# A change to a kernel

A Trainium2 kernel in Tile. Each change is traced through the code before it is run; then its result is given, and at the end why.

## The inputs

From the reference program:

~~~python
kernel_name = 'mk_gps_d1_gnn_r8_bff6d9'
~~~

The reference program's inputs, by name, type and shape:

~~~text
x: float32 [384, 1024]
src: int32 [12288]
dst: int32 [12288]
edge_type_5: int32 [12288]
L0_gnn_edge_type_weights: float32 [4]
L0_gnn_wq: float32 [1024, 1024]
L0_gnn_bq: float32 [1024]
L0_gnn_wk: float32 [1024, 1024]
L0_gnn_bk: float32 [1024]
L0_gnn_wv: float32 [1024, 1024]
L0_gnn_bv: float32 [1024]
L0_gnn_wiq: float32 [1024, 1024]
L0_gnn_biq: float32 [1024]
L0_gnn_wik: float32 [1024, 1024]
L0_gnn_bik: float32 [1024]
L0_gnn_wiv: float32 [1024, 1024]
L0_gnn_biv: float32 [1024]
L0_gnn_wo: float32 [1024, 1024]
L0_gnn_bo: float32 [1024]
L0_mix_Wq: float32 [1024, 1024]
L0_mix_bq: float32 [1024]
L0_mix_Wk: float32 [1024, 1024]
L0_mix_bk: float32 [1024]
L0_mix_Wv: float32 [1024, 1024]
L0_mix_bv: float32 [1024]
L0_mix_Wo: float32 [1024, 1024]
L0_mix_bo: float32 [1024]
L0_ffn_base_W: float32 [1024, 1024]
L0_ffn_base_b: float32 [1024]
L0_ffn_disc_mu: float32 [8, 1024]
L0_ffn_disc_sigma: float32 [8, 1024]
L0_ffn_down_W: float32 [8, 1024, 64]
L0_ffn_down_b: float32 [8, 64]
L0_ffn_up_W: float32 [8, 64, 1024]
L0_ffn_up_b: float32 [8, 1024]
L0_ffn_conv_W: float32 [8, 1024, 1024]
L0_ffn_conv_b: float32 [8, 1024]
~~~

## The kernel

This version passes the check below. Lines that stand in the diff are not repeated here, as marked.

~~~python
from contextlib import ExitStack
import numpy as np
import concourse.bass as bass
import concourse.tile as tile
from concourse import mybir
from concourse.masks import make_identity
F32 = mybir.dt.float32
F32R = mybir.dt.float32r
I32 = mybir.dt.int32
AF = mybir.ActivationFunctionType
ALU = mybir.AluOpType
# ... lines 12 to 17 stand in the diff
E = 12288
NC = E // 128
H = 16
NE = 8
R = 64
KC = D // 128
TC = N // 128
WAVE = 4
EPS = 1e-5
NOEDGE = -8e30
MATS = ["mix_q", "mix_k", "mix_v", "mix_o", "wv", "wiv", "wq", "wk", "wiq", "wik", "wo", "base"]
BIAS_COLS = ["mix_bq", "mix_bk", "mix_bv", "bv", "bq", "bk", "biq", "bik", "biv"]
def bcast_rows(ap, offset, n, parts=128):
    return bass.AP(tensor=ap.tensor, offset=ap.offset + offset, ap=[[0, parts], [1, n]])
def gps_layer(tc, A, out):
    nc = tc.nc
    stack = ExitStack()
    stack.enter_context(tc.manual_schedule(engines=ORDERED))
    pool = lambda name, bufs, **kw: stack.enter_context(tc.tile_pool(name=name, bufs=bufs, **kw))
    bc = lambda ap: ap.bitcast(F32)
    main = pool("main", 1)
    wp = pool("wp", 6)
    dram = pool("dram", 1, space=DRAM)
    psA = pool("psA", 2, space=PSUM)
    psS = pool("psS", 2, space=PSUM)
    psT = pool("psT", 2, space=PSUM)
    psO = pool("psO", 2, space=PSUM)
    def bank(p, name):
        return p.tile([128, 512], F32, tag="b", name=name)
    units = []
    for i in range(KC):
        units += [("mix_q", i), ("mix_k", i), ("mix_v", i)]
    units += [("mix_o", k) for k in range(KC)]
    for m in ["wv", "wiv", "wq", "wk"]:
        units += [(m, k) for k in range(KC)]
    for j in range(KC):
        units += [("wiq", j), ("wik", j)]
# ... lines 55 to 84 stand in the diff
    ident = main.tile([128, 128], F32, name="ident")
    make_identity(nc, ident)
    ones_f = main.tile([128, 128], F32, name="ones_f")
    nc.vector.memset(ones_f, 1.0)
    hsum = main.tile([128, 128], F32R, name="hsum")
    nc.vector.tensor_copy(hsum, ones_f)
    for r in range(2):
        nc.vector.tensor_scalar(hsum[r * 64:r * 64 + 64, (1 - r) * 64:(2 - r) * 64],
                                ones_f[r * 64:r * 64 + 64, :64], 0.0, None, op0=ALU.mult)
    eps = main.tile([128, 1], F32, name="eps")
    nc.vector.memset(eps, EPS)
# ... lines 96 to 120 stand in the diff
            pt = bank(psT, "ptx")
            for q in range(4):
                nc.tensor.transpose(pt[:, q * 128:(q + 1) * 128], src[:, (g * 4 + q) * 128:(g * 4 + q + 1) * 128], ident)
            p3 = pt.rearrange("p (q n) -> p q n", q=4)
            hd = hi[:, g * 4:g * 4 + 4, t * 128:(t + 1) * 128]
            nc.scalar.copy(hd, p3)
# ... lines 127 to 134 stand in the diff
            nc.tensor.matmul(ps[:, :N], lhsT=wh[:, k], rhs=xh[:, k], start=(k == 0), stop=False)
            nc.tensor.matmul(ps[:, :N], lhsT=wh[:, k], rhs=xl[:, k], start=False, stop=False)
            nc.tensor.matmul(ps[:, :N], lhsT=wl[:, k], rhs=xh[:, k], start=False, stop=(k == KC - 1))
            yield
    def drain(gen):
        for _ in gen:
            pass
    def m_step(ps, w, xh, xl, k, t, start, stop):
        wh, wl = w
        ts = slice(t * 128, (t + 1) * 128)
        for hf in range(2):
            hs = slice(hf * 512, (hf + 1) * 512)
            nc.tensor.matmul(ps[hf], lhsT=xh[:, k, ts], rhs=wh[:, hs], start=start, stop=False)
            nc.tensor.matmul(ps[hf], lhsT=xh[:, k, ts], rhs=wl[:, hs], start=False, stop=False)
# ... lines 149 to 154 stand in the diff
        ps = m_banks()
        for k in range(KC - tail):
# ... lines 157 to 164 stand in the diff
                m_step(ps[t], ws[k - KC + tail], xh, xl, k, t, k == 0, k == KC - 1)
            done(t, ps[t])
    def evac_s(ps, name, k, hi, lo):
        nc.scalar.activation(hi, ps[:, :N], AF.Identity, bias=bias(name, k), scale=1.0)
        nc.vector.scalar_tensor_tensor(lo, ps[:, :N], bias(name, k), bc(hi), op0=ALU.add, op1=ALU.subtract)
    table = dram.tile([N * N, 1], F32, name="table")
    mstack = ExitStack()
    mp = mstack.enter_context(tc.tile_pool(name="mp", bufs=2, side="right"))
    def mask_steps():
        ewb = mp.tile([128, 4], F32, name="ewb", bufs=1)
        nc.gpsimd.dma_start(ewb, bcast_rows(A["ew"], 0, 4))
        eT = mp.tile([128, 3, NC], I32, name="eT", bufs=1)
        nc.gpsimd.dma_start(eT, A["eT"].rearrange("p (a c) -> p a c", a=3))
        sp = mp.tile([128, 4, 4], F32, name="sp", bufs=1)
        nc.vector.tensor_scalar(sp[:, 0], ewb, -1.0, None, op0=ALU.mult)
        nc.vector.tensor_tensor(sp[:, 0], sp[:, 0], ewb, op=ALU.min)
        nc.scalar.activation(sp[:, 1], sp[:, 0], AF.Exp)
        nc.scalar.activation(sp[:, 2], sp[:, 1], AF.Ln, bias=1.0, scale=1.0)
        nc.vector.scalar_tensor_tensor(sp[:, 3], ewb, 0.0, sp[:, 2], op0=ALU.max, op1=ALU.add)
        w8 = mp.tile([128, 4], F32, name="w8", bufs=1)
        nc.vector.tensor_scalar(w8, sp[:, 3], 8.0, None, op0=ALU.mult)
        key = mp.tile([128, NC], F32, name="key", bufs=1)
        nc.vector.scalar_tensor_tensor(key, eT[:, 0], float(N), eT[:, 1], op0=ALU.mult, op1=ALU.add)
        typ = mp.tile([128, NC], F32, name="typ", bufs=1)
        nc.vector.tensor_copy(typ, eT[:, 2])
        val = mp.tile([128, NC], F32, name="val", bufs=1)
        tmp = mp.tile([128, NC], F32, name="tmp", bufs=1)
        nc.vector.tensor_scalar(val, typ, 0.0, w8[:, 3:4], op0=ALU.is_le, op1=ALU.mult)
        for t in range(4):
            nc.vector.tensor_scalar(tmp, typ, float(t + 1), w8[:, t:t + 1],
                                    op0=ALU.is_equal if t < 3 else ALU.is_ge, op1=ALU.mult)
            nc.vector.tensor_add(val, val, tmp)
        yield
        init = mp.tile([128, TC * N], F32, name="init", bufs=1)
        nc.gpsimd.memset(init, NOEDGE)
        w3 = mp.tile([128, 1], F32, name="w3", bufs=1)
        nc.vector.tensor_copy(w3, w8[:, 3:4])
        nc.gpsimd.dma_start(table.rearrange("(p m) o -> p (m o)", p=128), init)
        for t in range(TC):
            diag = bass.AP(tensor=table.tensor, offset=table.offset + t * 128 * (N + 1), ap=[[N + 1, 128], [1, 1]])
            nc.gpsimd.dma_start(diag, w3)
        up = mp.tile([128, WAVE * 128], F32, name="up", bufs=1)
        nc.gpsimd.memset(up, 1.0)
        nc.gpsimd.affine_select(up[:, :128], up[:, :128], pattern=[[1, 128]], base=0, channel_multiplier=-1,
                                compare_op=ALU.is_gt, fill=0.0)
        yield
        dep = mybir.DependencyInfo(mybir.DependencyClass.Sync, mybir.DependencyReason.DATA)
        dup = mp.tile([128, NC], F32, name="dup", bufs=1)
        idx = mp.tile([128, NC], I32, name="idx", bufs=1)
        prev = []
        for wv in range(NC // WAVE):
            gs = slice(wv * WAVE, (wv + 1) * WAVE)
            rs = mp.tile([128, 2, WAVE * 128], I32, name="rs")
            for i, n in enumerate(["src", "dst"]):
                nc.sync.dma_start(rs[:, i], bcast_rows(A[n], wv * WAVE * 128, WAVE * 128))
            rk = mp.tile([128, WAVE * 128], F32, name="rk", bufs=1)
            nc.vector.scalar_tensor_tensor(rk, rs[:, 0], float(N), rs[:, 1], op0=ALU.mult, op1=ALU.add)
            junk = mp.tile([128, WAVE * 128], F32, name="junk", bufs=1)
            for c in range(WAVE):
                L = (WAVE - c) * 128
                g = wv * WAVE + c
                nc.vector.scalar_tensor_tensor(junk[:, :L], rk[:, c * 128:], key[:, g:g + 1], up[:, :L],
                                               op0=ALU.is_equal, op1=ALU.mult, accum_out=dup[:, g:g + 1])
            nc.vector.scalar_tensor_tensor(idx[:, gs], dup[:, gs], float(N * N), key[:, gs], op0=ALU.mult, op1=ALU.add)
            cur = []
            for c in range(WAVE):
                g = wv * WAVE + c
                dma = nc.gpsimd.indirect_dma_start(
                    out=table, out_offset=bass.IndirectOffsetOnAxis(ap=idx[:, g:g + 1], axis=0),
                    in_=val[:, g:g + 1], in_offset=None, bounds_check=N * N - 1, oob_is_err=False)
                for o in cur:
                    tc.declare_no_dep(dma.ins, o.ins, reason="one wave writes each cell at most once")
                for o in prev:
                    tc.add_manual_dep(dma.ins, o.ins.name, dep, reason="a later edge wins")
                cur.append(dma)
            prev = cur
            yield
        rd = nc.gpsimd.dma_start(mask, table.rearrange("(t p m) o -> p t (m o)", p=128, t=TC))
        for o in prev:
            tc.add_manual_dep(rd.ins, o.ins.name, dep, reason="the last edges are in")
        yield
    masker = mask_steps()
    def mask_go(n=1):
        for _ in range(n):
# ... lines 249 to 257 stand in the diff
        for i in range(2):
            nc.gpsimd.dma_start(brow[:, i], bcast_rows(A["brow"], i * D, D))
        mask_go(2)
        for i in range(2):
            for t in range(TC):
                nc.gpsimd.tensor_tensor(x[:, t], x[:, t], brow[:, i], op=ALU.add)
        mh = main.tile([128, KC, N], F32R, tag="qh", name="mh")
        ml = main.tile([128, KC, N], F32R, tag="ql", name="ml")
        for i in range(KC):
            sq = []
            for m in "qk":
                ps = bank(psA, "ps")
                drain(s_steps(ps, "mix_" + m, i, xnh, xnl))
                s = ep.tile([128, N], F32, tag="sq" + m, name="sq")
                nc.scalar.activation(s, ps[:, :N], AF.Square, bias=bias("mix_b" + m, i), scale=1.0)
                sq.append(s)
            s2 = ep.tile([128, N], F32, name="s2")
            nc.vector.tensor_tensor(s2, sq[0], sq[1], op=ALU.add)
            ex = ep.tile([128, N], F32, name="ex")
            nc.scalar.activation(ex, s2, AF.Exp, scale=-0.5)
            eh = ep.tile([128, N], F32R, name="eh")
            nc.vector.tensor_copy(eh, ex)
            el = ep.tile([128, N], F32R, name="el")
            nc.vector.tensor_tensor(el, ex, bc(eh), op=ALU.subtract)
            pv = bank(psS, "pv")
            drain(s_steps(pv, "mix_v", i, xnh, xnl))
            pc = bank(psO, "pc")
            nc.tensor.matmul(pc[:, :N], lhsT=hsum, rhs=eh, start=True, stop=False)
            nc.tensor.matmul(pc[:, :N], lhsT=hsum, rhs=el, start=False, stop=True)
            vb = ep.tile([128, N], F32, name="vb")
            nc.scalar.activation(vb, pv[:, :N], AF.Identity, bias=bias("mix_bv", i), scale=1.0)
            cv = ep.tile([128, N], F32, name="cv")
            nc.vector.tensor_tensor(cv, vb, pc[:, :N], op=ALU.mult)
            split(mh[:, i], ml[:, i], cv)
            mask_go(1)
        def done_mix(t, ps):
            for hf in range(2):
                xs = x[:, t, hf * 512:(hf + 1) * 512]
                nc.vector.tensor_tensor(xs, ps[hf], xs, op=ALU.add)
        m_type("mix_o", mh, ml, done_mix)
    vstack = ExitStack()
    vk = vstack.enter_context(tc.tile_pool(name="vk", bufs=1))
    vh = vk.tile([128, KC, N], F32R, tag="vh", name="vh")
    vl = vk.tile([128, KC, N], F32R, tag="vl", name="vl")
    vst = vk.tile([128, TC, H, 128], F32R, name="vst")
    def proj(m, b, hi, lo):
        for i in range(KC):
# ... lines 305 to 311 stand in the diff
            p3 = ps[hf].rearrange("p (h d) -> p h d", d=64)
            hd = vst[:, t, hf * 8:(hf + 1) * 8, 0:64]
            nc.scalar.copy(hd, p3)
            nc.vector.tensor_tensor(vst[:, t, hf * 8:(hf + 1) * 8, 64:128], p3, bc(hd), op=ALU.subtract)
    m_type("wiv", vh, vl, done_v)
    qh = main.tile([128, KC, N], F32R, tag="qh", name="qh")
    ql = main.tile([128, KC, N], F32R, tag="ql", name="ql")
    proj("wq", "bq", qh, ql)
    kh = vk.tile([128, KC, N], F32R, tag="vh", name="kh")
    kl = vk.tile([128, KC, N], F32R, tag="vl", name="kl")
    proj("wk", "bk", kh, kl)
    mask_go(NC)
    mstack.close()
    oh = main.tile([128, KC, N], F32R, tag="xoh", name="oh")
# ... lines 326 to 451 stand in the diff
    x2h = main.tile([128, KC, N], F32R, tag="qh", name="x2h")
    x2l = main.tile([128, KC, N], F32R, tag="ql", name="x2l")
    ds8 = lp.tile([128, 2, NE, KC], F32, name="ds8")
    nc.gpsimd.dma_start(ds8, A["disc"].rearrange("p (a e k) -> p a e k", a=2, e=NE))
    iv = lp.tile([128, NE, KC], F32, name="iv")
    nc.vector.tensor_tensor(iv, ds8[:, 1], ds8[:, 1], op=ALU.mult)
    nc.vector.reciprocal(iv, iv)
    mi = lp.tile([128, NE, KC], F32, name="mi")
    nc.vector.tensor_tensor(mi, ds8[:, 0], iv, op=ALU.mult)
    mmi = lp.tile([128, NE, KC], F32, name="mmi")
    nc.vector.tensor_tensor(mmi, ds8[:, 0], mi, op=ALU.mult)
    iota = lp.tile([128, NE], F32, name="iota")
    for e in range(NE):
        nc.gpsimd.memset(iota[:, e:e + 1], float(e))
    baseb = lp.tile([65, D], F32, name="baseb")
    nc.gpsimd.dma_start(baseb[64:65], A["brow"][2:3])
    sums = lp.tile([128, 2, TC, KC], F32, name="sums")
    def stats(g, t, p3):
        nc.vector.tensor_reduce(sums[:, 0, t, g * 4:g * 4 + 4], p3, axis=AX.X, op=ALU.add)
# ... lines 471 to 487 stand in the diff
    nc.vector.tensor_scalar(m12[:, 0], m12[:, 0], -2.0 / N, None, op0=ALU.mult)
    nc.vector.tensor_scalar(m12[:, 1], m12[:, 1], 1.0 / N, None, op0=ALU.mult)
    t1 = lp.tile([128, NE, KC], F32, name="t1")
    t2 = lp.tile([128, NE, KC], F32, name="t2")
    nc.vector.tensor_tensor(t1, mi, m12[:, 0:1].broadcast_to([128, NE, KC]), op=ALU.mult)
    nc.vector.tensor_tensor(t2, iv, m12[:, 1:2].broadcast_to([128, NE, KC]), op=ALU.mult)
    nc.vector.tensor_tensor(t1, t1, t2, op=ALU.add)
    nc.vector.tensor_tensor(t1, t1, mmi, op=ALU.add)
    le = lp.tile([128, NE], F32, name="le")
    nc.vector.tensor_reduce(le, t1, axis=AX.X, op=ALU.add)
    pls = bank(psT, "pls")
    nc.tensor.matmul(pls[:, :NE], lhsT=ones_f, rhs=le, start=True, stop=True)
    loss = lp.tile([128, NE], F32, name="loss")
    nc.vector.tensor_scalar(loss, pls[:, :NE], 1.0 / D, None, op0=ALU.mult)
    lmin = lp.tile([128, 1], F32, name="lmin")
    nc.vector.tensor_reduce(lmin, loss, axis=AX.X, op=ALU.min)
    cand = lp.tile([128, NE], F32, name="cand")
    nc.vector.tensor_scalar(cand, loss, lmin, float(NE), op0=ALU.is_gt, op1=ALU.mult)
    nc.vector.tensor_tensor(cand, cand, iota, op=ALU.add)
    ef = lp.tile([128, 1], F32, name="ef")
    nc.vector.tensor_reduce(ef, cand, axis=AX.X, op=ALU.min)
    ei = lp.tile([128, 1], I32, name="ei")
# ... lines 510 to 523 stand in the diff
    nc.sync.dma_start(dbv, pick(A["downb"]).rearrange("o r u -> (o r) u"))
    dh = lp.tile([128, KC, R], F32R, name="dh")
    dl = lp.tile([128, KC, R], F32R, name="dl")
    split(dh, dl, dn)
    un = lp.tile([128, KC, R + 1], F32, name="un")
    nc.sync.dma_start(un, pick(A["up"]).rearrange("o p (k r) -> p (o k) r", k=KC))
    uh = lp.tile([128, KC, R + 1], F32R, name="uh")
    ul = lp.tile([128, KC, R + 1], F32R, name="ul")
    split(uh, ul, un)
    cb = lp.tile([65, D], F32, name="cb")
    nc.gpsimd.memset(cb[0:64], 0.0)
    nc.sync.dma_start(cb[64:65], pick(A["convb"]))
    nc.vector.tensor_tensor(cb[64:65], cb[64:65], baseb[64:65], op=ALU.add)
    hps = bank(psT, "hps")
    for k in range(KC):
        nc.tensor.matmul(hps[:R, :N], lhsT=dh[:, k], rhs=x2h[:, k], start=(k == 0), stop=False)
        nc.tensor.matmul(hps[:R, :N], lhsT=dh[:, k], rhs=x2l[:, k], start=False, stop=False)
        nc.tensor.matmul(hps[:R, :N], lhsT=dl[:, k], rhs=x2h[:, k], start=False, stop=(k == KC - 1))
    hr = lp.tile([R, N], F32, name="hr")
    nc.scalar.activation(hr, hps[:R, :N], AF.Relu, bias=dbv, scale=1.0)
    hh = lp.tile([R + 1, N], F32R, name="hh")
    hl = lp.tile([R + 1, N], F32R, name="hl")
# ... lines 546 to 579 stand in the diff
    mats = {
        "mix_q": s(g("L0_mix_Wq")), "mix_k": s(g("L0_mix_Wk")), "mix_v": s(g("L0_mix_Wv")), "mix_o": g("L0_mix_Wo"),
        "wv": s(g("L0_gnn_wv").T), "wiv": g("L0_gnn_wiv").T, "wq": s(g("L0_gnn_wq").T), "wk": s(g("L0_gnn_wk").T),
        "wiq": s(g("L0_gnn_wiq").T), "wik": s(g("L0_gnn_wik").T), "wo": g("L0_gnn_wo").T,
        "base": g("L0_ffn_base_W").T,
    }
    W = np.concatenate([np.ascontiguousarray(mats[m]).reshape(KC, 128, D) for m in MATS])
    names = ["L0_" + ("mix_" + b[4:] if b.startswith("mix_") else "gnn_" + b) for b in BIAS_COLS]
    bcol = np.stack([g(n).reshape(KC, 128) for n in names]).transpose(2, 0, 1).reshape(128, -1)
    brow = np.stack([g("L0_mix_bo"), g("L0_gnn_bo"), g("L0_ffn_base_b")])
    col = lambda n: g(n).reshape(NC, 128).T
    eT = np.concatenate([col("src"), col("dst"), col("edge_type_5")], axis=1)
    disc = np.stack([g("L0_ffn_disc_mu"), g("L0_ffn_disc_sigma")]).reshape(2, NE, KC, 128).transpose(3, 0, 1, 2)
    down = g("L0_ffn_down_W").reshape(NE, KC, 128, R).transpose(0, 2, 1, 3).reshape(NE, 128, KC * R)
    up = np.concatenate([g("L0_ffn_up_W"), g("L0_ffn_up_b")[:, None]], axis=1)
    up = up.reshape(NE, R + 1, KC, 128).transpose(0, 3, 2, 1).reshape(NE, 128, KC * (R + 1))
    conv = g("L0_ffn_conv_W").transpose(0, 2, 1)
    return {
        "x": g("x"), "src": g("src"), "dst": g("dst"), "eT": eT, "ew": g("L0_gnn_edge_type_weights"), "W": W,
        "bcol": bcol, "brow": brow, "disc": disc.reshape(128, -1), "down": down,
        "downb": g("L0_ffn_down_b").reshape(NE, R, 1), "up": up, "conv": conv, "convb": g("L0_ffn_conv_b"),
    }
def kernel(**inputs):
    import concourse.bacc as bacc
    from concourse.bass_utils import run_bass_kernel_spmd
    arrays = {"in_" + n: np.ascontiguousarray(a) for n, a in _layouts(inputs).items()}
    nc = bacc.Bacc("TRN2", target_bir_lowering=False, num_devices=1)
    aps = {n[3:]: nc.dram_tensor(n, a.shape, mybir.dt.from_np(a.dtype), kind="ExternalInput").ap()
           for n, a in arrays.items()}
    out = nc.dram_tensor("out", (N, D), F32, kind="ExternalOutput").ap()
    with tile.TileContext(nc) as tc:
        gps_layer(tc, aps, out)
    r = run_bass_kernel_spmd(nc, [arrays], core_ids=[0])
    return r.results[0]["out"]
~~~

## The check

Each version is built for the chip and then run in the instruction-level simulator with its race detector on. The run must end, and the outputs must be finite and agree with the reference within bounds. A version can fail by a data race, a semaphore race, a deadlock, NaN or inf, wrong values, a read of memory that it has not written, or a refusal by the build. The simulator fills memory that was never written with NaN and refuses most reads of bytes that still belong to an earlier tile. Tile gives a tile its slot at its first write; tiles of one tag take their slots in the order in which the code first writes them, while other ready work may be reordered; a deadlock over slots is found when the kernel is built. The race detector takes semaphore waits and drains, with what follows from them, as order. Queue order serves between TensorE's matmuls and transposes, except in the row-tile case below; on another engine it does not order a compute instruction's write after an earlier compute instruction's read, whatever the distance. It also counts as data races, when nothing orders them, two engines on one PSUM bank and 32-partition quadrant, reads included; two matmuls from different row tiles of one tiling mode into one bank and quadrant; and two Pool instructions in which different Q7 cores both read or both write the same 16 partitions, the cores being counted from each operand's start partition. A wait on an engine's compute instruction covers its earlier compute instructions. Most reads of SBUF or PSUM bytes last written under another tensor's name are refused, padding included.

## Change 1, to the kernel above

~~~diff
--- before.py
+++ after.py
@@ -12,6 +12,8 @@
 AX = mybir.AxisListType
 PSUM = bass.MemoryType.PSUM
 DRAM = bass.MemoryType.DRAM
+AHEAD = 3
+ACT_NORM = (2,)
 ORDERED = {mybir.EngineType.PE, mybir.EngineType.DVE, mybir.EngineType.Activation}
 N = 384
 D = 1024
@@ -55,30 +57,29 @@
     units += [("wo", k) for k in range(KC)]
     pos = {u: i for i, u in enumerate(units)}
     ready = {}
-    def split(hi, lo, src):
+    def split(hi, lo, src, low=None):
         nc.scalar.copy(hi, src)
-        nc.vector.tensor_tensor(lo, src, bc(hi), op=ALU.subtract)
-    def load_unit(src, key, pool_=wp, tags=("wh", "wl"), bufs=None):
+        (low or nc.vector).tensor_tensor(lo, src, bc(hi), op=ALU.subtract)
+    def load_unit(src, key, pool_=wp, tags=("wh", "wl"), bufs=None, low=None):
         raw = wp.tile([128, D], F32, tag="raw", name="raw", bufs=2)
         nc.sync.dma_start(raw, src)
         wh = pool_.tile([128, D], F32R, tag=tags[0], name="wh", bufs=bufs)
         wl = pool_.tile([128, D], F32R, tag=tags[1], name="wl", bufs=bufs)
-        split(wh, wl, raw)
+        split(wh, wl, raw, low)
         ready[key] = (wh, wl)
     nxt = [0]
     def prefetch(upto):
         while nxt[0] < len(units) and nxt[0] <= upto:
             m, k = units[nxt[0]]
-            load_unit(A["W"][MATS.index(m) * KC + k], units[nxt[0]])
+            load_unit(A["W"][MATS.index(m) * KC + k], units[nxt[0]], low=nc.gpsimd if nxt[0] == 0 else None)
             nxt[0] += 1
     def unit(m, k, ahead=4, cap=None):
         prefetch(min(pos[(m, k)] + ahead, pos[cap] if cap else len(units)))
         return ready[(m, k)]
     nc.scalar.preload_act_table_set("natural_log_exp_and_others")
     x = main.tile([128, TC, D], F32, name="x")
-    for t, e in enumerate([nc.sync, nc.scalar, nc.gpsimd]):
-        e.dma_start(x[:, t], A["x"][t * 128:(t + 1) * 128])
-    prefetch(1)
+    for t in range(TC):
+        nc.sync.dma_start(x[:, t], A["x"][t * 128:(t + 1) * 128])
     bcol = main.tile([128, len(BIAS_COLS), KC], F32, name="bcol")
     nc.scalar.dma_start(bcol, A["bcol"].rearrange("p (b k) -> p b k", k=KC))
     bias = lambda name, k: bcol[:, BIAS_COLS.index(name), k:k + 1]
@@ -96,25 +97,25 @@
     mask = main.tile([128, TC, N], F32, name="mask")
     xnh = main.tile([128, KC, N], F32R, tag="xoh", name="xnh")
     xnl = main.tile([128, KC, N], F32R, tag="xol", name="xnl")
-    def rstd_of(var, sp, tag):
-        ln = sp.tile([128, 1], F32, tag="ln" + tag, name="ln")
-        nc.scalar.activation(ln, var, AF.Ln, bias=eps, scale=1.0)
-        y = sp.tile([128, 1], F32, tag="y" + tag, name="y")
-        nc.scalar.activation(y, ln, AF.Exp, scale=-0.5)
-        ve = sp.tile([128, 1], F32, tag="ve" + tag, name="ve")
-        nc.vector.tensor_scalar(ve, var, EPS, -0.5, op0=ALU.add, op1=ALU.mult)
-        z = sp.tile([128, 1], F32, tag="z" + tag, name="z")
-        nc.vector.scalar_tensor_tensor(z, y, ve, y, op0=ALU.mult, op1=ALU.mult)
-        r = sp.tile([128, 1], F32, tag="r" + tag, name="r")
-        nc.vector.scalar_tensor_tensor(r, z, 1.5, y, op0=ALU.add, op1=ALU.mult)
-        return r
-    def layernorm(src, dst, sp, tag=""):
+    def ln_stats(src, sp, tag=""):
         st = sp.tile([128, 2, 6], F32, tag="st" + tag, name="st")
         for c in range(2):
             nc.vector.bn_stats(st[:, c], src[:, c * 512:(c + 1) * 512])
         mv = sp.tile([128, 2], F32, tag="mv" + tag, name="mv")
         nc.vector.bn_aggr(mv, st)
-        r = rstd_of(mv[:, 1:2], sp, tag)
+        ln = sp.tile([128, 1], F32, tag="ln" + tag, name="ln")
+        nc.scalar.activation(ln, mv[:, 1:2], AF.Ln, bias=eps, scale=1.0)
+        y = sp.tile([128, 1], F32, tag="y" + tag, name="y")
+        nc.scalar.activation(y, ln, AF.Exp, scale=-0.5)
+        ve = sp.tile([128, 1], F32, tag="ve" + tag, name="ve")
+        nc.vector.tensor_scalar(ve, mv[:, 1:2], EPS, -0.5, op0=ALU.add, op1=ALU.mult)
+        return mv, y, ve
+    def ln_norm(src, dst, stats, sp, tag=""):
+        mv, y, ve = stats
+        z = sp.tile([128, 1], F32, tag="z" + tag, name="z")
+        nc.vector.scalar_tensor_tensor(z, y, ve, y, op0=ALU.mult, op1=ALU.mult)
+        r = sp.tile([128, 1], F32, tag="r" + tag, name="r")
+        nc.vector.scalar_tensor_tensor(r, z, 1.5, y, op0=ALU.add, op1=ALU.mult)
         nc.vector.tensor_scalar(dst, src, mv[:, 0:1], r, op0=ALU.subtract, op1=ALU.mult)
     def transpose_tile(src, t, hi, lo, each=None):
         for g in range(2):
@@ -127,8 +128,8 @@
             nc.vector.tensor_tensor(lo[:, g * 4:g * 4 + 4, t * 128:(t + 1) * 128], p3, bc(hd), op=ALU.subtract)
             if each is not None:
                 each(g, t, p3)
-    def s_steps(ps, m, i, xh, xl, wide=N):
-        wh, wl = unit(m, i)
+    def s_steps(ps, m, i, xh, xl, ahead=4):
+        wh, wl = unit(m, i, ahead=ahead)
         wh = wh.rearrange("p (k o) -> p k o", k=KC)
         wl = wl.rearrange("p (k o) -> p k o", k=KC)
         for k in range(KC):
@@ -149,6 +150,15 @@
         for hf in range(2):
             hs = slice(hf * 512, (hf + 1) * 512)
             nc.tensor.matmul(ps[hf], lhsT=xl[:, k, ts], rhs=wh[:, hs], start=False, stop=stop)
+    def m_half(ps, w, xh, xl, k, t, start, stop):
+        wh, wl = w
+        ts = slice(t * 128, (t + 1) * 128)
+        for hf in range(2):
+            hs = slice(hf * 512, (hf + 1) * 512)
+            nc.tensor.matmul(ps[hf], lhsT=xh[:, k, ts], rhs=wh[:, hs], start=start, stop=False)
+            nc.tensor.matmul(ps[hf], lhsT=xh[:, k, ts], rhs=wl[:, hs], start=False, stop=False)
+            nc.tensor.matmul(ps[hf], lhsT=xl[:, k, ts], rhs=wh[:, hs], start=False, stop=stop)
+            yield
     def m_banks():
         return [[bank(p, "pm") for _ in range(2)] for p in (psA, psS, psO)]
     def m_type(m, xh, xl, done, tail=3):
@@ -157,8 +167,7 @@
             w = unit(m, k)
             for t in range(TC):
                 m_step(ps[t], w, xh, xl, k, t, k == 0, False)
-            if k % 2 == 0:
-                mask_go(1)
+            mask_go(1)
         ws = [unit(m, k, ahead=3) for k in range(KC - tail, KC)]
         for t in range(TC):
             for k in range(KC - tail, KC):
@@ -249,9 +258,13 @@
             next(masker, None)
     with tc.tile_pool(name="early", bufs=2) as ep:
         xn = ep.tile([128, TC, D], F32, name="xn", bufs=1)
+        st = [ln_stats(x[:, 0], ep, "0")]
         for t in range(TC):
-            layernorm(x[:, t], xn[:, t], ep)
-        for t in range(TC):
+            if t + 1 < TC:
+                st.append(ln_stats(x[:, t + 1], ep, str(t + 1)))
+            ln_norm(x[:, t], xn[:, t], st[t], ep, str(t))
+            if t == 1:
+                prefetch(0)
             transpose_tile(xn[:, t], t, xnh, xnl)
         prefetch(4)
         brow = ep.tile([128, 2, D], F32, name="brow", bufs=1)
@@ -305,7 +318,6 @@
             ps = bank(psA, "ps")
             drain(s_steps(ps, m, i, xnh, xnl))
             evac_s(ps, b, i, hi[:, i], lo[:, i])
-            mask_go(1)
     proj("wv", "bv", vh, vl)
     def done_v(t, ps):
         for hf in range(2):
@@ -326,126 +338,116 @@
     ol = main.tile([128, KC, N], F32R, tag="xol", name="ol")
     astack = ExitStack()
     ap = astack.enter_context(tc.tile_pool(name="ap", bufs=2, side="right"))
-    def head_steps(h, q2, k2, ot):
-        r = slice(64 * (h % 2), 64 * (h % 2) + 64)
-        o = slice(64 - 64 * (h % 2), 128 - 64 * (h % 2))
-        nm = ap.tile([128, TC], F32, name="nm")
-        sm = ap.tile([128, TC], F32, name="sm")
-        rc = ap.tile([128, TC], F32, name="rc")
-        pn = []
-        for n in range(TC):
+    class Head:
+        def __init__(self, h, q2, k2, ot):
+            self.h, self.q2, self.k2, self.ot = h, q2, k2, ot
+            self.r = slice(64 * (h % 2), 64 * (h % 2) + 64)
+            self.o = slice(64 - 64 * (h % 2), 128 - 64 * (h % 2))
+            self.nm, self.sm, self.rc = [ap.tile([128, TC], F32, tag=t, name=t) for t in ("nm", "sm", "rc")]
+            self.p, self.pT = [], []
+        def score(self, n):
             ns = slice(n * 128, (n + 1) * 128)
             ps = bank(psS, "psc")
             for i, (a, b) in enumerate([(0, 0), (0, 1), (1, 0)]):
-                nc.tensor.matmul(ps[:, :N], lhsT=q2[a][r, ns], rhs=k2[b][r], start=(i == 0), stop=(i == 2))
+                nc.tensor.matmul(ps[:, :N], lhsT=self.q2[a][self.r, ns], rhs=self.k2[b][self.r], start=(i == 0), stop=(i == 2))
             p = ap.tile([128, N], F32, tag="p", name="p", bufs=6)
             nc.vector.tensor_tensor_reduce(out=p, in0=ps[:, :N], in1=mask[:, n], scale=-0.125, scalar=3e38,
-                                           op0=ALU.add, op1=ALU.min, accum_out=nm[:, n:n + 1])
-            nc.scalar.activation(p, p, AF.Exp, bias=nm[:, n:n + 1], scale=-1.0, accum_out=sm[:, n:n + 1])
-            nc.vector.reciprocal(rc[:, n:n + 1], sm[:, n:n + 1])
-            nc.vector.tensor_scalar(p, p, rc[:, n:n + 1], None, op0=ALU.mult)
-            pn.append(p)
-            yield
-        yield "softmax"
-        pT = []
-        for mt in range(TC):
+                                           op0=ALU.add, op1=ALU.min, accum_out=self.nm[:, n:n + 1])
+            nc.scalar.activation(p, p, AF.Exp, bias=self.nm[:, n:n + 1], scale=-1.0, accum_out=self.sm[:, n:n + 1])
+            self.p.append(p)
+        def norm(self, n):
+            nc.vector.reciprocal(self.rc[:, n:n + 1], self.sm[:, n:n + 1])
+            if n in ACT_NORM:
+                nc.scalar.activation(self.p[n], self.p[n], AF.Copy, scale=self.rc[:, n:n + 1])
+            else:
+                nc.vector.tensor_scalar(self.p[n], self.p[n], self.rc[:, n:n + 1], None, op0=ALU.mult)
+        def flip(self, mt):
             pt = bank(psT, "pt")
             for n in range(TC):
-                nc.tensor.transpose(pt[:, n * 128:(n + 1) * 128], pn[n][:, mt * 128:(mt + 1) * 128], ident)
+                nc.tensor.transpose(pt[:, n * 128:(n + 1) * 128], self.p[n][:, mt * 128:(mt + 1) * 128], ident)
             ph = ap.tile([128, N], F32R, tag="ph", name="ph", bufs=3)
             nc.scalar.copy(ph, pt[:, :N])
             pl = ap.tile([128, N], F32R, tag="pl", name="pl", bufs=4)
             nc.vector.tensor_tensor(pl, pt[:, :N], bc(ph), op=ALU.subtract)
-            pT.append((ph, pl))
-            yield
-        yield "transposed"
-        po = bank(psO, "po")
-        for mt in range(TC):
-            for i in range(2):
-                nc.tensor.matmul(po[:, :N], lhsT=vst[:, mt, h], rhs=pT[mt][i], start=(mt == 0 and i == 0),
-                                 stop=(mt == TC - 1 and i == 1))
-            yield
-        bt = ap.tile([128, N], F32, name="bt")
-        nc.scalar.copy(bt[r], po[o, :N])
-        nc.vector.scalar_tensor_tensor(ot[r], po[r, :N], bias("biv", h // 2)[r], bt[r], op0=ALU.add, op1=ALU.add)
-        yield "done"
-    def until(gen, stop):
-        for s in gen:
-            if s == stop:
-                return
-    def mix_gens(a, b, na=1, nb=1):
-        la = lb = True
-        while la or lb:
-            for _ in range(na):
-                if la:
-                    s = next(a, "end")
-                    la = s is None
-            for _ in range(nb):
-                if lb:
-                    s = next(b, "end")
-                    lb = s is None
-    def chain(*gens):
-        for g in gens:
-            yield from g
-    def part(gen):
-        for s in gen:
-            if s is not None:
-                return
-            yield
+            self.pT.append((ph, pl))
+        def values(self):
+            po = bank(psO, "po")
+            for mt in range(TC):
+                for i in range(2):
+                    nc.tensor.matmul(po[:, :N], lhsT=vst[:, mt, self.h], rhs=self.pT[mt][i], start=(mt == 0 and i == 0),
+                                     stop=(mt == TC - 1 and i == 1))
+            bt = ap.tile([128, N], F32, name="bt")
+            r = self.r
+            nc.scalar.copy(bt[r], po[self.o, :N])
+            nc.vector.scalar_tensor_tensor(self.ot[r], po[r, :N], bias("biv", self.h // 2)[r], bt[r],
+                                           op0=ALU.add, op1=ALU.add)
     def qk_tiles(m):
         return [ap.tile([128, N], F32R, tag=m + s, name=m + s) for s in "hl"]
-    def attention_stages(j, q2, k2):
-        ot = ap.tile([128, N], F32, name="ot", bufs=1)
-        a = head_steps(2 * j, q2, k2, ot)
-        b = head_steps(2 * j + 1, q2, k2, ot)
-        def first():
-            yield from part(a)
-        def second():
-            yield from part(b)
-            yield from part(a)
-            yield from part(a)
-        def third():
-            yield from part(b)
-            yield from part(b)
-        def finish():
+    def run(pieces, gens):
+        gens = list(gens)
+        for p in pieces:
+            if not isinstance(p, int):
+                p()
+                continue
+            for _ in range(p):
+                while gens and next(gens[0], "end") == "end":
+                    gens.pop(0)
+        for g in gens:
+            drain(g)
+    def pair_pieces(a, b, before, conv):
+        S, Nm, T = (lambda h, n: lambda: h.score(n)), (lambda h, n: lambda: h.norm(n)), (lambda h, m: lambda: h.flip(m))
+        first = [S(a, 0), 1, S(a, 1), Nm(a, 0), 1, before, S(a, 2), Nm(a, 1), 2, Nm(a, 2), conv, 2,
+                 T(a, 0), 1, T(a, 1), 1, T(a, 2)]
+        second = [S(b, 0), 1, S(b, 1), Nm(b, 0), 1, S(b, 2), Nm(b, 1), 1, Nm(b, 2), a.values, conv, 3,
+                  T(b, 0), 1, T(b, 1), 1, T(b, 2)]
+        return first, second
+    def pair_end(j, b, ot):
+        def go():
+            b.values()
             split(oh[:, j], ol[:, j], ot)
-        return first, second, third, finish
-    prev = None
+        return go
+    nothing = lambda: None
+    prev, before = None, nothing
     for j in range(KC):
         q2 = qk_tiles("q")
         k2 = qk_tiles("k")
-        for m, dst, bn, src in (("wiq", q2, "biq", (qh, ql)), ("wik", k2, "bik", (kh, kl))):
+        at = [0]
+        def conv():
+            prefetch(pos[("wiq", j)] + AHEAD + at[0])
+            at[0] += 1
+        first, second = pair_pieces(*prev, before, conv) if prev else ([conv, 8], [conv, 8])
+        for m, dst, bn, src, pieces in (("wiq", q2, "biq", (qh, ql), first), ("wik", k2, "bik", (kh, kl), second)):
             ps = bank(psA, "ps")
-            mm = s_steps(ps, m, j, *src)
-            if prev is None:
-                drain(mm)
-            elif m == "wiq":
-                mix_gens(prev[0](), mm, 1, 2)
-            else:
-                mix_gens(prev[1](), mm, 1, 1)
-                drain(prev[2]())
+            run(pieces, [s_steps(ps, m, j, *src, ahead=0)])
             evac_s(ps, bn, j, dst[0], dst[1])
-        if prev is not None:
-            prev[3]()
-        prev = attention_stages(j, q2, k2)
-    EARLY = 5
+        if prev:
+            before = pair_end(j - 1, prev[1], ot)
+        ot = ap.tile([128, N], F32, name="ot", bufs=1)
+        prev = (Head(2 * j, q2, k2, ot), Head(2 * j + 1, q2, k2, ot))
     pw = [[bank(psA, "pm") for _ in range(2)]]
+    nw = [0]
+    def conv():
+        prefetch(min(pos[("wo", 4)] + nw[0], pos[("wo", 5)]))
+        nw[0] += 1
+    def wo_step(t, k):
+        m_step(pw[t], unit("wo", k, ahead=0), oh, ol, k, t, k == 0, k == KC - 1)
     def wo_early():
-        for k in range(EARLY):
-            m_step(pw[0], unit("wo", k, cap=("wo", EARLY)), oh, ol, k, 0, k == 0, False)
-            yield
-    we = wo_early()
-    mix_gens(prev[0](), part(we), 1, 1)
-    drain(prev[1]())
-    drain(we)
-    drain(prev[2]())
-    prev[3]()
-    pw += [[bank(p, "pm") for _ in range(2)] for p in (psS, psO)]
-    for k in range(EARLY):
-        for t in (1, 2):
-            m_step(pw[t], ready[("wo", k)], oh, ol, k, t, k == 0, False)
+        for k in range(6):
+            for _ in m_half(pw[0], unit("wo", k, ahead=0), oh, ol, k, 0, k == 0, False):
+                yield
+    first, second = pair_pieces(*prev, before, conv)
+    run(first + second, [wo_early()])
+    pw.append([bank(psS, "pm") for _ in range(2)])
+    for k in range(3):
+        wo_step(1, k)
+    pair_end(KC - 1, prev[1], ot)()
+    pw.append([bank(psO, "pm") for _ in range(2)])
+    for k in range(3):
+        wo_step(2, k)
         if k < 2:
-            prefetch(pos[("wo", EARLY + 1 + k)])
+            prefetch(pos[("wo", 6 + k)])
+    for t in (1, 2):
+        wo_step(t, 3)
     astack.close()
     vstack.close()
     lp = pool("lp", 1)
@@ -471,17 +473,54 @@
         s = lp.tile([128, 4, 128], F32, name="sqx", bufs=2)
         nc.scalar.activation(s, p3, AF.Square)
         nc.vector.tensor_reduce(sums[:, 1, t, g * 4:g * 4 + 4], s, axis=AX.X, op=ALU.add)
-    def done_wo(t, ps):
+    xn2, st2 = {}, {}
+    def ln2_a(t):
         for hf in range(2):
             xs = x[:, t, hf * 512:(hf + 1) * 512]
-            nc.vector.tensor_tensor(xs, ps[hf], xs, op=ALU.add)
-        xn2 = lp.tile([128, D], F32, name="xn2", bufs=2)
-        layernorm(x[:, t], xn2, lp)
-        transpose_tile(xn2, t, x2h, x2l, stats)
-    for t in range(TC):
-        for k in range(EARLY, KC):
-            m_step(pw[t], unit("wo", k), oh, ol, k, t, False, k == KC - 1)
-        done_wo(t, pw[t])
+            nc.vector.tensor_tensor(xs, pw[t][hf], xs, op=ALU.add)
+        st2[t] = ln_stats(x[:, t], lp)
+    def ln2_b(t):
+        xn2[t] = lp.tile([128, D], F32, name="xn2", bufs=2)
+        ln_norm(x[:, t], xn2[t], st2[t], lp)
+    def ln2_c(t):
+        transpose_tile(xn2[t], t, x2h, x2l, stats)
+    nb = [0]
+    def base_unit():
+        k = nb[0]
+        nb[0] += 1
+        load_unit(A["W"][MATS.index("base") * KC + k], ("base", k), *((wp,) if k < 5 else (lp, ("bh", "bl"), 3)))
+    pb = []
+    def base(t, *ks):
+        if len(pb) == t:
+            pb.append([bank((psA, psS, psO)[t], "pb") for _ in range(2)])
+        for k in ks:
+            m_step(pb[t], ready[("base", k)], x2h, x2l, k, t, k == 0, False)
+    for k in (6, 7):
+        wo_step(0, k)
+    ln2_a(0)
+    base_unit()
+    ln2_b(0)
+    base_unit()
+    for k in range(4, KC):
+        wo_step(1, k)
+    ln2_a(1)
+    wo_step(2, 4)
+    ln2_c(0)
+    ln2_b(1)
+    for k in range(5, KC):
+        wo_step(2, k)
+        base_unit()
+    ln2_a(2)
+    base(0, 0)
+    ln2_c(1)
+    ln2_b(2)
+    base_unit()
+    base(0, 1, 2)
+    ln2_c(2)
+    base_unit()
+    base(0, 3)
+    base_unit()
+    base(0, 4)
     m12 = lp.tile([128, 2, KC], F32, name="m12")
     nc.vector.tensor_tensor(m12, sums[:, :, 0], sums[:, :, 1], op=ALU.add)
     nc.vector.tensor_tensor(m12, m12, sums[:, :, 2], op=ALU.add)
@@ -510,14 +549,10 @@
     nc.vector.tensor_copy(ei, ef)
     ex_reg = nc.sync.value_load(ei[0:1, 0:1], min_val=0, max_val=NE - 1)
     pick = lambda a: a[bass.ds(ex_reg, 1)]
-    for k in range(KC):
-        load_unit(A["W"][MATS.index("base") * KC + k], ("base", k), *((wp,) if k < 5 else (lp, ("bh", "bl"), 3)))
-    pb = m_banks()
-    def base(t):
-        for k in range(KC):
-            m_step(pb[t], ready[("base", k)], x2h, x2l, k, t, k == 0, False)
-    base(0)
-    base(1)
+    base(0, 5)
+    base(0, 6)
+    base(0, 7)
+    base(1, *range(KC))
     dn = lp.tile([128, KC, R], F32, name="dn")
     nc.sync.dma_start(dn, pick(A["down"]).rearrange("o p (k r) -> p (o k) r", k=KC))
     dbv = lp.tile([R, 1], F32, name="dbv")
@@ -546,34 +581,37 @@
     nc.vector.tensor_copy(hh[R:R + 1], ones_f[R:R + 1, 0:1].broadcast_to([1, N]))
     nc.vector.tensor_scalar(hl[R:R + 1], bc(hh[R:R + 1]), 0.0, None, op0=ALU.mult)
     split(hh[:R], hl[:R], hr)
-    base(2)
-    pM = [bank(psT, "pM") for _ in range(2)]
-    for k in range(KC):
-        load_unit(pick(A["conv"])[:, k * 128:(k + 1) * 128].rearrange("o p d -> (o p) d"), ("conv", k))
-        ch, cl = ready[("conv", k)]
-        for i, (a, b) in enumerate([(uh, ch), (uh, cl), (ul, ch)]):
-            for hf in range(2):
-                nc.tensor.matmul(pM[hf][:R + 1], lhsT=a[:, k], rhs=b[:, hf * 512:(hf + 1) * 512],
-                                 start=(k == 0 and i == 0), stop=(k == KC - 1 and i == 2))
+    def conv_unit(k):
+        load_unit(pick(A["conv"])[:, k * 128:(k + 1) * 128].rearrange("o p d -> (o p) d"), ("conv", k),
+                  *((wp,) if k < 5 else (lp, ("bh", "bl"), 3)))
+    conv_unit(0)
+    for k in (5, 6, 7, 0, 1, 2, 3, 4):
+        base(2, k)
+        if k != 4:
+            conv_unit(k if k > 4 else k + 1)
     mm = lp.tile([R + 1, D], F32, name="mm")
     Mh = lp.tile([R + 1, D], F32R, name="Mh")
     Ml = lp.tile([R + 1, D], F32R, name="Ml")
     for hf in range(2):
         hs = slice(hf * 512, (hf + 1) * 512)
-        nc.vector.tensor_tensor(mm[:, hs], pM[hf][:R + 1], cb[:, hs], op=ALU.add)
+        pM = bank(psT, "pM")
+        for n, k in enumerate((0, 5, 6, 7, 1, 2, 3, 4)):
+            ch, cl = ready[("conv", k)]
+            for i, (a, b) in enumerate([(uh, ch), (uh, cl), (ul, ch)]):
+                nc.tensor.matmul(pM[:R + 1], lhsT=a[:, k], rhs=b[:, hs], start=(n == 0 and i == 0),
+                                 stop=(n == KC - 1 and i == 2))
+        nc.vector.tensor_tensor(mm[:, hs], pM[:R + 1], cb[:, hs], op=ALU.add)
         split(Mh[:, hs], Ml[:, hs], mm[:, hs])
-    for t in range(TC):
-        ts = slice(t * 128, (t + 1) * 128)
-        ot = lp.tile([128, D], F32, name="ot", bufs=2)
-        for hf in range(2):
-            hs = slice(hf * 512, (hf + 1) * 512)
+    for hf in range(2):
+        hs = slice(hf * 512, (hf + 1) * 512)
+        for t in range(TC):
+            ts = slice(t * 128, (t + 1) * 128)
+            ot = lp.tile([128, 512], F32, name="ot", bufs=3)
             for i, (a, b) in enumerate([(hh, Mh), (hh, Ml), (hl, Mh)]):
                 nc.tensor.matmul(pb[t][hf], lhsT=a[:, ts], rhs=b[:, hs], start=False, stop=(i == 2))
-            nc.vector.tensor_tensor(ot[:, hs], pb[t][hf], x[:, t, hs], op=ALU.add)
-            nc.sync.dma_start(out[ts, hs], ot[:, hs])
+            nc.vector.tensor_tensor(ot, pb[t][hf], x[:, t, hs], op=ALU.add)
+            nc.sync.dma_start(out[ts, hs], ot)
     stack.close()
-def _rows(w):
-    return w.reshape(KC * 128, D)
 def _layouts(i):
     s = lambda w: w.reshape(KC, 128, KC, 128).transpose(2, 1, 0, 3)
     g = lambda n: np.asarray(i[n])
~~~

### Trace

1. The hunks, in diff order.
- Constants: `AHEAD = 3`, `ACT_NORM = (2,)`.
- `split`/`load_unit`/`prefetch`: `low` sends the subtract of unit 0 to GpSimd (tags `raw` x2, `wh`/`wl` x6).
- x loads all go on `nc.sync`; `prefetch(1)` is removed.
- Layernorm is split into `ln_stats` and `ln_norm`; the early tags are suffixed by t.
- `s_steps` gains `ahead`; `m_half` is new; the `mask_go` cadence changes.
- Attention: class `Head`, `run`, `pair_pieces`, `pair_end`; tags p x6, ph x3, pl x4, ot x1, nm/sm/rc x2; banks psS/psT/psO/psA.
- `wo`: k 0..5 early for t=0, the rest by `wo_step`.
- `ln2_a/b/c`, `base_unit` and `base(t, *ks)` replace `done_wo` and the whole-tile base calls.
- `conv_unit` is interleaved with `base(2, k)`; pM's bank is now taken inside the loop over hf, one half after the other.
- The output loop runs hf outermost, with `ot` [128,512] x3.

2. GpSimd subtract: raw, `bc(wh)` and wl are all in SBUF, with both inputs starting at partition 0. The Trainium skill's GPSIMD page allows elementwise work there and forbids PSUM operands. The two producers, the DMA into raw and the ScalarE copy into wh, come before it as tile dependencies. The operands are legal.

3. Early layernorm: `ln_stats(x[:, 0], ep, "0")`, then at t=0 stats 1 and norm 0; t=1 stats 2 and norm 1; t=2 norm 2. Each t has its own tags, so no live mv, y or ve is overwritten. At t=1 `prefetch(0)` loads unit 0, and `prefetch(4)` later loads 1..4. Closed by `units[nxt[0]]` being read in order. The growth is only small columns.

4. Does the attention loading hold more than six units? `proj("wk")` with ahead=4 already loads up to wik1. At j=0 the first `conv` asks for pos+3 (wik1, nothing new), and the second for pos+4 (wiq2), which needs a slot freed by a unit before wiq0. In a middle trip, j=4: pos+3 is wik5, which needs wik2's slot; pos+4 is wiq6, which needs wiq3's slot. Both are finished. At j=7: wo1 and wo2. No cycle.

5. Heads, at j=3 (pair 2). S(a,0..2) takes three p slots, last read by the flips of pair 1's a. `before` runs pair 1's `b.values`, releasing its three ph, then `split` reads ot. Only afterwards do T(a,0..2) write three ph. `a.values` runs before T(b,0), so three ph suffice. ot has one slot: pair 1's is read in `before`, and pair 2's is first written in the later `a.values`. q2/k2 of pair 2 are read while j=3's go to the second slot. Does `pair_end` capture the wrong ot? `before = pair_end(j - 1, prev[1], ot)` precedes the new `ot =`, so it captures the pair's own.

6. ACT normalisation: `AF.Copy` with a [128,1] scale, in place on p[2], all SBUF. The ScalarE page gives `func(scale * in + bias)`, with scale allowed as a pointer operand. rc is written by `reciprocal` before it, on another engine, and Tile waits for it. Closed.

7. wo early: 12 yields against 16 requested in `first + second`. k=0,1 are used before the first `conv`; wo2 is resident; `conv` brings wo3 and wo4. Yield 11 calls `unit("wo", 5, ahead=0)` itself and loads wo5 into wik7's slot, which is free. oh column 5 is complete from the `before` of j=7. The later call `prefetch(pos[("wo", 6 + k)])` follows `wo_step(2, k)`, the last reader of wo0 and then wo1. pw[1] takes psS after all scores; pw[2] takes psO after the last `values`. No slot cycle.

8. Wo accumulation: t=0 goes k=0..5 then 6,7; t=1 and t=2 go 0,1,2,3 then 4..7. `k == 0` is the first matmul into each bank, so start is right here. `ln2_a` reads each after k=7.

9. lp layernorm: order a0,b0,a1,c0,b1,a2,c1,b2,c2. The one-slot mv/y/ve of t are last read in b(t), before a(t+1). xn2 has two slots; t=2's write comes after c0. Base units: base0 takes wo2's slot and base1 wo3's, both done after `wo_step(t, 3)`; base2, 3 and 4 take wo4, 5 and 6, each issued after that unit's last `wo_step(2, ...)`; base5..7 use bh/bl.

10. `base` contents for t=0: calls 0; 1,2; 3; 4; 5; 6; 7. k=0 is first. For t=1: `range(KC)`, k=0 first. Their banks, psA and psS, were read by `ln2_a(0)` and `ln2_a(1)` beforehand. Correct.

11. `base` for t=2: the loop is `for k in (5, 6, 7, 0, 1, 2, 3, 4): base(2, k)`, and the body is `m_step(pb[t], ready[("base", k)], x2h, x2l, k, t, k == 0, False)`. First trip, k=5: start=False into fresh pb[2] banks of psO, with x rows 256..383. Trips k=6 and 7: start=False too. Fourth trip, k=0: start=True on the first matmul of each half. Is the sum of 5,6,7 preserved? The PSUM page says a `first_mm` matmul clears the bank's written bits and overwrites its output. The output is the full [128,512] bank, so everything from k=5,6,7 is replaced. Trips 1,2,3,4 then add. The result holds only k=0..4 of eight.

12. Can anything restore the lost terms? The remaining writers of pb[2] are the three final matmuls per half, start=False, carrying only hh/hl with Mh/Ml. The output is `pb[t][hf] + x`. So output rows 256..383 lack the base contribution of 384 of 1024 input features. `x2h` is a normalised activation, so the missing product is not small rounding.

13. What does k=5 accumulate onto? Those psO banks were last written as pw[2], whose bits are still set, so k=5 adds onto older sums. That stale material is overwritten by k=0 in the same way and does not reach the output. If the simulator counted a matmul's accumulation as a read under another tile's name, the run could be refused here first. The accumulation is part of the write, so finite wrong values are more likely.

14. Conv slots: conv0 takes wo7's slot; conv5..7 take base5..7's bh/bl after their t=2 use; conv1..4 take base0..3's. pM's order 0,5,6,7,1,2,3,4 uses `n == 0`, so the start flag is right there. That contrasts with step 11. The output loop reads each `pb[t][hf]` after its stop, and ot has three slots.

15. Weighing: loads, slots, heads and the early wo close. The t=2 base group starts its accumulation at the fourth of eight k steps, on every schedule, because PE order follows the code. The forecast is finite values wrong in the last 128 rows, with a stale-tile refusal at k=5 as the lesser possibility.

Verdict before the run: it gives wrong values (chance of passing: 3 in 100).

### Result

The version read memory that it had not written, or went out of bounds.

~~~text
RuntimeError: Attempt to read data for psum tensor pb_5134 (id: 221) accessed memory that's potentially conflicting with
  - pm_4639 (line 48, 
~~~

## Trying a fix

Step 11 found the flag fault; step 13 named this refusal. `pb_5134` is likely a half of `pb[2]`, opened at `k=5`, and `pm_4639` the `pw[2]` tile before it in `psO`; the message is cut after "line 48". The starting flag must follow issue order, as pM's `n == 0` does.

~~~diff
--- before.py
+++ after.py
@@ -492,8 +492,9 @@
     pb = []
     def base(t, *ks):
-        if len(pb) == t:
+        fresh = len(pb) == t
+        if fresh:
             pb.append([bank((psA, psS, psO)[t], "pb") for _ in range(2)])
         for k in ks:
-            m_step(pb[t], ready[("base", k)], x2h, x2l, k, t, k == 0, False)
+            m_step(pb[t], ready[("base", k)], x2h, x2l, k, t, fresh and k == ks[0], False)
     for k in (6, 7):
         wo_step(0, k)
~~~

The call that creates a pair of banks now starts both halves with its first k: 0 for t=0 and t=1, 5 for t=2. Every later k adds, so all eight terms survive and nothing older is read. Matmul count, tiles and slots stay the same. The remaining risk is a race or refusal after this point that the early stop hid; the conv slots and the order of pM show none. Chance of passing: 90 in 100.

The patched version passed the check.

The pass confirms that starting each pair of base banks at its first issued k removes the refusal, and that nothing later in the check fails; the patched version was not run on a chip. The patch changes no flag for t=0 or t=1, so the refused `pb` tile was a half of `pb[2]`, as the try called likely. The patch cures the fault: all eight k terms of t=2 now survive. It adds no ordering and gives up no part of the change. Hunks that no run tested alone are not proven singly.

## Why change 1 failed

By the PSUM page, a matmul without `first_mm` adds where the written bit is set, and an add takes in the old contents. The check refuses most reads of bytes last written under another tensor's name. For a sum that fills its bank and is not zeroed beforehand, start therefore belongs to the first matmul issued into the fresh tile, whichever k that is, and to no later one.

Before the change `for k in range(KC)` issued k=0 first in every base group, so `k == 0` and issue order agreed. On a chip k=5, 6 and 7 would add onto old sums, then k=0 would overwrite them: wrong numbers and no error, by the same page (not run).

The trace in hindsight. The forecast of a failure was right but its kind was wrong, though step 11 found the guilty line and order. Step 13 asked whether the accumulation would count as a read under another tile's name, then closed with "The accumulation is part of the write, so finite wrong values are more likely". Nothing printed supports that inference. Step 13 itself had established that the psO bits were still set from `pw[2]`, so the k=5 matmul meets the refusal before k=0 can overwrite anything.

Step 15 took that inference over and called the refusal the lesser possibility, although it is met first.

Step 7 holds: eight yields in `first` and three in `second` come before the second `conv`, so yield 11 loads wo5 through `unit("wo", k, ahead=0)` and the second `conv` finds nothing left to load. The patched version leaves those lines as they were, and it passed.

To carry over. When a change reorders the k steps of a PSUM accumulation, check that start falls on the first matmul issued into each new tile that is not zeroed beforehand, and on no later matmul of the sum, since a later start drops what was added before it. If the first matmul lacks start and the bank holds another tile's sums with the written bits still set, its accumulation is itself a read of the older tile, which the check refuses before any wrong value appears.
